# A change to a kernel

A Trainium2 kernel in raw Bass. Each change is traced through the code before it is run; then its result is given, and at the end why.

## The inputs

From the reference program:

~~~python
kernel_name = 'mk_perceiver_d4_seqx_r4_9edc8f'
~~~

The reference program's inputs, by name, type and shape:

~~~text
x: float32 [64, 32, 256]
ctx_1024: float32 [64, 257, 256]
fside_1x1xSxS2_0: float32 [1, 1, 32, 257]
mask_BxS2_ik0: int32 [64, 257]
mask_Bx1x1xS2_bf1: bool [64, 1, 1, 257]
L0_xattn_Wq_c: float32 [256, 256]
L0_xattn_bq_c: float32 [256]
L0_xattn_Wk_s: float32 [256, 256]
L0_xattn_bk_s: float32 [256]
L0_xattn_Wv_s: float32 [256, 256]
L0_xattn_bv_s: float32 [256]
L0_xattn_Wq_s: float32 [256, 256]
L0_xattn_bq_s: float32 [256]
L0_xattn_Wk_c: float32 [256, 256]
L0_xattn_bk_c: float32 [256]
L0_xattn_Wv_c: float32 [256, 256]
L0_xattn_bv_c: float32 [256]
L0_xattn_Wg: float32 [256, 512]
L0_xattn_bg: float32 [256]
L0_attn_w_q: float32 [256, 256]
L0_attn_w_k: float32 [256, 256]
L0_attn_w_v: float32 [256, 256]
L0_attn_w_o: float32 [256, 256]
L0_attn_b_o: float32 [256]
L0_ffn_ln_scale: float32 [256]
L0_ffn_ln_bias: float32 [256]
L0_ffn_attn_w: float32 [256, 256]
L0_ffn_attn_b: float32 [256]
L0_ffn_gate_w: float32 [8, 256]
L0_ffn_w1: float32 [8, 256, 1024]
L0_ffn_b1: float32 [8, 1024]
L0_ffn_w2: float32 [8, 1024, 256]
L0_ffn_b2: float32 [8, 256]
L0_ffn_next_w: float32 [256, 256]
L0_ffn_next_b: float32 [256]
L1_xattn_Wq: float32 [256, 256]
L1_xattn_bq: float32 [256]
L1_xattn_Wk: float32 [256, 256]
L1_xattn_bk: float32 [256]
L1_xattn_Wv: float32 [256, 256]
L1_xattn_bv: float32 [256]
L1_xattn_Wo: float32 [256, 256]
L1_xattn_bo: float32 [256]
L1_attn_Wq: float32 [512, 256]
L1_attn_bq: float32 [512]
L1_attn_Wk: float32 [512, 256]
L1_attn_bk: float32 [512]
L1_attn_Wv: float32 [512, 256]
L1_attn_bv: float32 [512]
L1_attn_Wo: float32 [256, 512]
L1_attn_bo: float32 [256]
L1_ffn_gamma: float32 [256]
L1_ffn_beta: float32 [256]
L1_ffn_w_q: float32 [2048, 256]
L1_ffn_keys: float32 [8, 64, 2, 128]
L1_ffn_key_in: float32 [4096, 256]
L1_ffn_key_out: float32 [4096, 256]
L2_xattn_Wq: float32 [256, 256]
L2_xattn_bq: float32 [256]
L2_xattn_Wk: float32 [256, 256]
L2_xattn_bk: float32 [256]
L2_xattn_Wv: float32 [256, 256]
L2_xattn_bv: float32 [256]
L2_xattn_Wo: float32 [256, 256]
L2_xattn_bo: float32 [256]
L2_attn_q_w: float32 [256, 256]
L2_attn_q_b: float32 [256]
L2_attn_k_w: float32 [256, 256]
L2_attn_k_b: float32 [256]
L2_attn_v_w: float32 [256, 256]
L2_attn_v_b: float32 [256]
L2_attn_o_w: float32 [256, 256]
L2_attn_o_b: float32 [256]
L2_ffn_router_w: float32 [8, 256]
L2_ffn_experts_bias: float32 [8]
L2_ffn_w1: float32 [8, 256, 512]
L2_ffn_w3: float32 [8, 256, 512]
L2_ffn_w2: float32 [8, 512, 256]
L2_ffn_sw1: float32 [1, 256, 512]
L2_ffn_sw3: float32 [1, 256, 512]
L2_ffn_sw2: float32 [1, 512, 256]
L3_xattn_Wq: float32 [256, 16, 16]
L3_xattn_Wk: float32 [256, 16, 16]
L3_xattn_Wv: float32 [256, 16, 16]
L3_xattn_Wo: float32 [16, 16, 256]
L3_attn_W_kqv: float32 [256, 768]
L3_attn_b_kqv: float32 [768]
L3_attn_W_proj: float32 [256, 256]
L3_attn_b_proj: float32 [256]
L3_attn_slopes: float32 [16]
L3_ffn_router_w: float32 [8, 256]
L3_ffn_router_bias: float32 [8]
L3_ffn_sw1: float32 [256, 512]
L3_ffn_sw3: float32 [256, 512]
L3_ffn_sw2: float32 [512, 256]
L3_ffn_ew1: float32 [8, 256, 256]
L3_ffn_ew2: float32 [8, 256, 256]
~~~

## The kernel

This version passes the check below. Parts that the changes do not touch are left out, as marked.

~~~python
from contextlib import ExitStack
import numpy as np
import concourse.bass as bass
from concourse import mybir
from concourse.alu_op_type import AluOpType as ALU
ACT = mybir.ActivationFunctionType
F32 = mybir.dt.float32
BF16 = mybir.dt.bfloat16
I32 = mybir.dt.int32
U8 = mybir.dt.uint8
U32 = mybir.dt.uint32
X = mybir.AxisListType.X
P = 128
D = 256
C = D // P
B = 64
S = 32
KEYS = 257
T = B * S
NT = T // P
BT = P // S
H = 16
HD = D // H
# ... lines 24 to 61 left out
    where, at = {}, 0
# ... lines 63 to 65 left out
    table = np.concatenate([np.asarray(a, np.float32) for a in parts.values()], axis=1)
    return np.ascontiguousarray(table), where, np.stack([lo, hi], axis=1).reshape(-1)
# ... lines 68 to 78 left out
    def table(self, name, rows=P):
        at, n = self.where[name]
        return self.const[0:rows, at:at + n]
# ... lines 82 to 100 left out
    def wait_for_pack(self, engine):
        engine.wait_ge(self.pack_loaded[self.number], 16)
def semaphores(nc, tag, names):
    return {n: nc.alloc_semaphore(f"{tag}_{n}") for n in names.split()}
LN_SEMS = "var_ready stats_ready mean_ready rstd_ready xn_ready"
def wait(engine, sem, n):
    engine.wait_ge(sem, n)
    engine.nop(nofuse=True)
def layer_norm_root(pool, nc, s, n, mean, rstd, minus_half):
    wait(pool, s["mean_ready"], n)
    nc.gpsimd.tensor_scalar(mean[:, 1:2], mean[:, 1:2], EPS, None, ALU.add).then_inc(s["var_ready"], 1)
    pool.wait_ge(s["var_ready"], n)
    nc.gpsimd.tensor_tensor(rstd, mean[:, 1:2], minus_half, ALU.pow).then_inc(s["rstd_ready"], 1)
def after(engine, sem, count, alone=False):
    if isinstance(count, int) and count < 1:
        return
    if alone:
        wait(engine, sem, count)
    else:
        engine.wait_ge(sem, count)
def staged_tiles(engine, turn, count=NT):
# ... lines 122 to 130 left out
def norm_stats(dve, nc, s, n, x_tile, stats, mean):
    nc.vector.bn_stats(stats, x_tile).then_inc(s["stats_ready"], 1)
    wait(dve, s["stats_ready"], n)
    nc.vector.bn_aggr(mean, stats).then_inc(s["mean_ready"], 1)
def normed(dve, nc, s, n, x_tile, xn, mean, rstd):
    dve.wait_ge(s["rstd_ready"], n)
    nc.vector.tensor_scalar(xn, x_tile, mean[:, 0:1], rstd, ALU.subtract, ALU.mult).then_inc(s["xn_ready"], 1)
# ... lines 138 to 140 left out
def self_attention(core, tag, rope=False, alibi=False):
    nc = core.nc
    R, HH = 4, 2
    HE = HD + 1
    QA = 2 if rope else 1
    XA = QA + 1
    with ExitStack() as ctx:
        def sb(name, shape, dt=F32):
            return ctx.enter_context(nc.sbuf_tensor(f"{tag}_{name}", shape, dt))
        def ps(name, shape):
            return ctx.enter_context(nc.psum_tensor(f"{tag}_{name}", shape, F32))
        s = semaphores(nc, tag, LN_SEMS + """ turned xnT_ready qk_ready qkr_ready v_ready
            qT_ready kraw_ready qrot_ready krot_ready k_turned kT_ready q_spread v_spread scores_ready biased_ready
            max_ready shifted_ready exp_ready inv_ready probs_turned o_ready ctx_normed ctxT_ready y_ready x_biased x_done
            cleared filled bias_1 bias_2 q_turned_1 q_turned_2""")
        pack = core.pack(tag)
        wt = {k: pack[k] for k in ("q", "k", "v", "o", "qr", "kr") if k in pack}
        cols = {k: pack[k] for k in ("bq", "bk", "bv", "bqr", "bkr") if k in pack}
# ... lines 159 to 165 stand in the diff
        probsT = sb("probsT", [P, R, BT, S])
        big, rinv = sb("big", [P, R, BT]), sb("rinv", [P, R, 4])
        mixed, ctxT = sb("mixed", [P, R, 4, HD]), sb("ctxT", [P, C, P])
        x_plus_bo = sb("x_plus_bo", [P, D])
        if rope:
            kraw, qrot, krot = sb("kraw", [P, C, P]), sb("qrot", [P, C, P]), sb("krot", [P, C, P])
        if alibi:
            slope = pack["slope"]
            bias = sb("bias", [P, R, S])
        ps_t = ps("ps_t", [P, 2, C, P])
        ps_qk = ps("ps_qk", [P, 2, C, P])
        ps_s = ps("ps_s", [P, R, 512])
        ps_o = ps("ps_o", [P, 512])[:, 0:R * 4 * HE].rearrange("p (r g e) -> p r g e", r=R, g=4)
        ps_y = ps_s[:, R - 1, P:P + D]
        if rope:
            ps_qkr = ps("ps_qkr", [P, 2, C, P])
            ps_v = ps_s[:, 0, P:P + D]
        else:
            ps_v = ps("ps_v", [P, 512])[:, 0:D]
        ps_v = ps_v.rearrange("p (b n) -> p b n", b=BT)
        scored = ps_s[:, :, 0:BT * S].rearrange("p r (b k) -> p r b k", b=BT)
        ident = core.table("ident")
        scores_read = s["biased_ready"] if alibi else s["shifted_ready"]
        block = ctx.enter_context(nc.Block())
        def all_turns(engine, turn):
# ... lines 191 to 198 left out
        def there(i, k):
            return not isinstance(i, int) or 0 <= i + k < NT
        def is_turn(i, k):
            return isinstance(i, int) and i == k
        def by_token(t):
            return t.rearrange("p c (b q) -> p (c b) q", b=BT)
        def turns(name):
            return core.table(name).unsqueeze(1).broadcast_to([P, C * BT, S])
# ... lines 207 to 214 left out
                nc.gpsimd.tensor_tensor(by_token(kraw[:]), by_token(kraw[:]), turns("cosine"), ALU.mult)
# ... lines 216 to 220 left out
                nc.gpsimd.tensor_tensor(kT[:, slot], kraw[:], krot[:], ALU.add).then_inc(s["kT_ready"], 1)
# ... lines 222 to 230 left out
                    nc.gpsimd.tensor_tensor(x_plus_bo[:], core.x[:, i, :], bo[:], ALU.add).then_inc(s["x_biased"], 1)
            all_turns(pool, turn)
        @block.tensor
        def _(pe):
# ... lines 235 to 272 left out
            def queries_and_keys(n, slot):
                after(pe, s["qT_ready"], n - 1)
                after(pe, s["kraw_ready"] if rope else s["kT_ready"], n - 1)
                pe.wait_ge(s["xnT_ready"], n)
                projections(n, slot, ps_qk, "qk", "qk_ready")
# ... lines 278 to 281 left out
            def values(n, slot):
# ... lines 283 to 286 left out
                for b in range(BT):
                    for c in range(C):
                        by_head = wt["v"][:, c, :].rearrange("p (a r h d) -> p a h r d", a=C, r=R, h=HH)
                        for g in range(4):
                            at = slice(32 * g, 32 * g + 32)
                            last = nc.tensor.matmul(ps_v[at, b, :], xnT[:, slot, c, S * b:S * b + S],
                                                    by_head[:, g // HH, g % HH], start=(c == 0), stop=(c == C - 1),
                                                    skip_group_check=True, tile_position=(0, 32 * g))
                last.then_inc(s["v_ready"], 1)
            def weighed_values(n, slot):
                after(pe, s["ctx_normed"], n - 1)
                pe.wait_ge(s["v_spread"], n)
                wait(pe, s["probs_turned"], n)
# ... lines 300 to 304 left out
                last.then_inc(s["o_ready"], 1)
            def output(i, n):
                pe.wait_ge(s["ctxT_ready"], n)
# ... lines 308 to 311 left out
                last.then_inc(s["y_ready"], 1)
            def turn(i, par):
                if is_turn(i, -XA):
                    core.wait_for_pack(pe)
                if there(i, 0):
                    scores(i + 1, par)
                if there(i, -1) or there(i, XA):
# ... lines 319 to 332 stand in the diff
        @block.scalar
        def _(act):
            def kept(dst, src, column):
                if column not in cols:
                    return nc.scalar.copy(dst, src)
# ... lines 338 to 355 stand in the diff
                else:
                    after(act, s["scores_ready"], n - 2)
# ... lines 358 to 364 stand in the diff
                nc.scalar.activation(shifted[:], shifted[:], ACT.Exp).then_inc(s["exp_ready"], 1)
            def spread_values(n, slot):
                after(act, s["o_ready"], n - 2)
                act.wait_ge(s["v_ready"], n)
                for g in range(4):
                    at = slice(32 * g, 32 * g + 32)
                    last = nc.scalar.copy(v_by_head[at, slot, :, :, g, 0:HD],
                                          ps_v[at].rearrange("p b (r d) -> p b r d", r=R))
                last.then_inc(s["v_spread"], 1)
# ... lines 374 to 380 stand in the diff
                if there(i, QA):
                    keep_queries_and_keys(i + QA + 1, (par + QA) % 2)
                if there(i, 1):
# ... lines 384 to 389 stand in the diff
        @block.vector
        def _(dve):
            def fill():
                nc.vector.memset(v_by_head[:], 0.0).then_inc(s["cleared"], 1)
                dve.wait_ge(s["cleared"], 1)
# ... lines 395 to 407 left out
            def norm_context(n):
                dve.wait_ge(s["o_ready"], n)
                nc.vector.reciprocal(rinv[:], ps_o[:, :, :, HD]).then_inc(s["inv_ready"], 1)
                after(dve, s["turned"], n + XA)
                dve.wait_ge(s["inv_ready"], n)
                nc.vector.tensor_tensor(mixed[:], ps_o[:, :, :, 0:HD], rinv[:].unsqueeze(3).broadcast_to([P, R, 4, HD]),
                                        ALU.mult).then_inc(s["ctx_normed"], 1)
            def less_maximum(n):
                dve.wait_ge(s["scores_ready"], n)
# ... lines 417 to 422 left out
                nc.vector.tensor_reduce(big[:], level, X, ALU.max).then_inc(s["max_ready"], 1)
                dve.wait_ge(s["max_ready"], n)
                nc.vector.tensor_tensor(shifted[:], level, big[:].unsqueeze(3).broadcast_to([P, R, BT, S]),
                                        ALU.subtract).then_inc(s["shifted_ready"], 1)
            def turn_probs(n):
                dve.wait_ge(s["exp_ready"], n)
                after(dve, s["o_ready"], n - 1)
                nc.vector.transpose(probsT[:].rearrange("p r b k -> p (r b k)"),
                                    shifted[:].rearrange("p r b k -> p (r b k)")).then_inc(s["probs_turned"], 1)
# ... lines 432 to 448 stand in the diff
                dve.wait_ge(s["y_ready"], n)
                dve.wait_ge(s["x_biased"], n)
                nc.vector.tensor_tensor(core.x[:, i - 1, :], ps_y, x_plus_bo[:], ALU.add).then_inc(s["x_done"], 1)
            def turn(i, par):
                if there(i, -1):
                    norm_context(i)
                if there(i, 0):
                    less_maximum(i + 1)
                if there(i, XA + 1):
# ... lines 458 to 471 stand in the diff
    nc = core.nc
    K2 = KEYS - 1
    R, HH = 4, 2
    with ExitStack() as ctx:
        def sb(name, shape, dt=F32):
            return ctx.enter_context(nc.sbuf_tensor(f"{tag}_{name}", shape, dt))
        def ps(name, shape):
            return ctx.enter_context(nc.psum_tensor(f"{tag}_{name}", shape, F32))
        s = semaphores(nc, tag, LN_SEMS + """ xn_turned xnT_ready q_ready qT_ready q_spread
# ... lines 481 to 486 left out
        pack = core.pack(tag)
        wt, wo = {k: pack[k] for k in "qkv"}, pack["o"]
        cols = {k: pack[k] for k in ("bq", "bk") if k in pack}
# ... lines 490 to 492 left out
        stats, mean, rstd = sb("stats", [P, 6]), sb("mean", [P, 2]), sb("rstd", [P, 1])
        xn, xnT, qT = sb("xn", [P, D]), sb("xnT", [P, C, P]), sb("qT", [P, C, P])
# ... lines 495 to 498 left out
        kT = sb("kT", [P, BT, C, KEYS])
        v = sb("v", [P, BT, 2, D])
        scores = sb("scores", [P, BT, R, KEYS])
        bias = sb("bias", [P, BT, KEYS]) if mask else pack["bias"]
        mask_raw = sb("mask_raw", [P, BT, KEYS], mask_type) if mask else None
        minus_big, rsum, rinv = sb("minus_big", [P, BT, R]), sb("rsum", [P, BT, R]), sb("rinv", [P, BT, R])
        big = sb("big", [P, BT, R])
        share, tail_share = sb("share", [P, 2, R, 32]), sb("tail_share", [P, 2, R, 32])
        shareT = sb("shareT", [P, 2, P])
        probsT = sb("probsT", [P, 2, 2, R, P])
        weighed = sb("weighed", [P, C, HH, S])
        oT = sb("oT", [P, C, BT, S])
        x_plus_bo = sb("x_plus_bo", [P, D])
        ps_s = ps("ps_s", [P, R, 512])
        ps_kv = ps("ps_kv", [P, 2, K2])
        ps_p = ps("ps_p", [P, R, P])
        ps_o, ps_x = ps("ps_o", [P, 512]), ps("ps_x", [P, 512])
        ps_out, ps_share, ps_kt = ps_o[:, 0:P], ps_o[:, P:2 * P], ps_o[:, 256:256 + C * B]
        ps_q, ps_y = ps_x[:, 0:D], ps_x[:, D:2 * D]
        ps_vt = ps_p[0:B].rearrange("p r k -> p (r k)")[:, 0:D]
        ident = core.table("ident")
# ... lines 520 to 592 left out
                            nc.gpsimd.tensor_tensor(x_plus_bo[:], core.x[:, i, :], rows["bo"][:], ALU.add).then_inc(
                                s["x_biased"], 1)
# ... lines 595 to 617 left out
                nc.tensor.transpose(ps_q[:, P:D], xn[:, P:D], ident).then_inc(s["xn_turned"], 1)
# ... lines 619 to 746 left out
            def keep_xnT(n):
                act.wait_ge(s["xn_turned"], n)
                nc.scalar.copy(xnT[:].rearrange("p c n -> p (c n)"), ps_q).then_inc(s["xnT_ready"], 1)
# ... lines 750 to 824 left out
        def _(dve):
# ... lines 826 to 843 left out
                    nc.vector.tensor_tensor(v_tail[:], ps_vt, rows["bv"][0:B], ALU.add).then_inc(s["tail_values"], 1)
# ... lines 845 to 866 left out
                    last = nc.vector.tensor_tensor(v[:, b], ps_kv[:], rows["bv"][:].unsqueeze(1).broadcast_to(
                        [P, 2, D]), ALU.add)
# ... lines 869 to 899 left out
                    nc.vector.tensor_tensor(core.x[:, i, :], ps_y, x_plus_bo[:], ALU.add).then_inc(s["x_done"], 1)
                else:
                    nc.vector.tensor_tensor(core.x[:, i, :], ps_y, core.x[:, i, :], ALU.add).then_inc(s["x_done"], 1)
# ... lines 903 to 932 left out
            maxima((1, 1))
            all_tiles(dve, turn)
            add_output(NT - 1, NT)
def complex_attention(core, tag):
# ... lines 937 to 1120 stand in the diff
    K2 = KEYS - 1
    scale = float(1.0 / np.sqrt(D))
    with ExitStack() as ctx:
        def sb(name, shape, dt=F32):
            return ctx.enter_context(nc.sbuf_tensor(f"{tag}_{name}", shape, dt))
        def ps(name):
            return ctx.enter_context(nc.psum_tensor(f"{tag}_{name}", [P, 512], F32))
        s = semaphores(nc, tag, LN_SEMS + """ cleared sel_loaded ctx_loaded
# ... lines 1129 to 1135 left out
        wt = core.pack(tag)
        wg = wt["Wg"]
        cols = {k: wt[k] for k in ("bq_c", "bk_c", "bk_s", "bq_s")}
        rows = {k: wt[k] for k in ("bv_c", "bv_s", "bg")}
        ctxT = sb("ctxT", [P, C, BT, KEYS])
# ... lines 1141 to 1143 left out
        stats, mean, rstd = sb("stats", [P, 6]), sb("mean", [P, 2]), sb("rstd", [P, 1])
        xn, xnT = sb("xn", [P, D]), sb("xnT", [P, C, P])
        qT, kT, v = sb("qT", [P, C, P]), sb("kT", [P, C, P]), sb("v", [P, D])
# ... lines 1147 to 1158 left out
        ps_t, ps_qk, ps_s1, ps_v, ps_f, ps_sel, ps_x, ps_y = (ps(f"bank{k}") for k in range(8))
        ident = core.table("ident")
# ... lines 1161 to 1183 left out
            def turn(i, now, ahead, ahead2):
                if ahead2:
                    layer_norm_root(pool, nc, s, i + 3, mean[:], rstd[:], core.table("minus_half"))
# ... lines 1187 to 1196 left out
            def chunk(oc):
                return slice(oc * P, oc * P + P)
# ... lines 1199 to 1219 left out
            def values(n):
                after(pe, s["s2c_kept"], n - 1)
                product(ps_v[:, 0:D], lambda c: xnT[:, c, :], lambda c: wt["Wv_c_T"][:, c, :]).then_inc(s["v_ready"], 1)
# ... lines 1223 to 1332 left out
            def keep_xnT(n):
                act.wait_ge(s["xn_turned"], n)
                nc.scalar.copy(xnT[:].rearrange("p c n -> p (c n)"), ps_t[:, 0:D]).then_inc(s["xnT_ready"], 1)
# ... lines 1336 to 1369 left out
            def keep_context(n):
                after(act, s["c2s_ready"], n - 1)
                act.wait_ge(s["pc_turned"], n)
                nc.scalar.copy(pcT[:].rearrange("p c n -> p (c n)"), ps_t[:, D:2 * D]).then_inc(s["pcT_ready"], 1)
# ... lines 1374 to 1425 left out
            def keep_context(n):
                dve.wait_ge(s["rows_loaded"], n * (16 * (BT + 1)))
                after(dve, s["pc_turned"], n - 1)
                dve.wait_ge(s["pc_ready"], n)
                nc.vector.scalar_tensor_tensor(pc[:], ctx_last[:], probs1[:, K2:KEYS], ps_f[:, 0:D], ALU.mult,
                                               ALU.add).then_inc(s["pc_kept"], 1)
# ... lines 1432 to 1438 left out
            def keep_values(n):
                after(dve, s["s2c_ready"], n - 1)
                dve.wait_ge(s["v_ready"], n)
                nc.vector.tensor_tensor(v[:], ps_v[:, 0:D], rows["bv_c"][:], ALU.add).then_inc(s["v_kept"], 1)
# ... lines 1443 to 1466 left out
                nc.vector.tensor_tensor(core.x[:, i, :], core.x[:, i, :], diff[:], ALU.add).then_inc(s["x_done"], 1)
# ... lines 1468 to 1496 left out
def fixed_experts_ffn(core, tag):
    nc = core.nc
    E, HID = 8, 4 * D
    HC = HID // P
    U = NT // E
    N = U * P
    w = "L0_ffn_"
    with ExitStack() as ctx:
        def sb(name, shape, dt=F32):
            return ctx.enter_context(nc.sbuf_tensor(f"{tag}_{name}", shape, dt))
        def ps(name, shape):
            return ctx.enter_context(nc.psum_tensor(f"{tag}_{name}", shape, F32))
# ... lines 1509 to 1511 left out
        turned = [nc.alloc_semaphore(f"{tag}_turned{u}") for u in range(U)]
# ... lines 1513 to 1516 left out
        pack = core.pack(tag)
        attn_w, next_w, next_b = pack["attn_w"], pack["next_w"], pack["next_b"]
        cols = {k: pack[k] for k in ("ln_scale", "ln_bias", "attn_b")}
        w1, w2 = sb("w1", [P, C, HID]), sb("w2", [P, HC, D])
        b1, b2 = sb("b1", [P, HC]), sb("b2", [P, C])
        stats, mean, rstd = sb("stats", [P, 2, U, 6]), sb("mean", [P, 2, U, 2]), sb("rstd", [P, 2, U])
# ... lines 1523 to 1527 left out
        ps_t, ps_a = ps("ps_t", [P, 4, P]), ps("ps_a", [P, C, N])
        ps_h = ps("ps_h", [P, HC // 2, 2, N])
        ps_e, ps_y = ps("ps_e", [P, C, N]), ps("ps_y", [P, U, D])
        ident = core.table("ident")
# ... lines 1532 to 1546 left out
            def turn(e, now, ahead, ahead2):
                if ahead2:
                    for a in range(2):
                        for u in range(U):
                            layer_norm_root(pool, nc, ln[a][u], e + 3, mean[:, a, u], rstd[:, a, u:u + 1],
                                            core.table("minus_half"))
# ... lines 1553 to 1695 left out
            def add_output(e, n):
                dve.wait_ge(s["gelu_ready"], n)
                for u in range(U):
                    last = nc.vector.tensor_tensor(core.x[:, e + E * u, :], core.x[:, e + E * u, :], y[:, u],
                                                   ALU.add)
                last.then_inc(s["x_done"], 1)
# ... lines 1702 to 1721 left out
        for slot in range(2):
# ... lines 1723 to 1725 left out
def normed_features(core, tag, xnT_all, router=None, prefetch=None):
    nc = core.nc
    E = 8
    with ExitStack() as ctx:
        def sb(name, shape, dt=F32):
            return ctx.enter_context(nc.sbuf_tensor(f"{tag}_{name}", shape, dt))
        def ps(name, shape):
            return ctx.enter_context(nc.psum_tensor(f"{tag}_{name}", shape, F32))
        s = semaphores(nc, tag, """stats_ready mean_ready var_ready rstd_ready xn_ready weights_loaded
            xn_turned xnT_ready bank_read logits_ready logits_kept""")
        stats, mean, rstd = sb("stats", [P, NT, 6]), sb("mean", [P, NT, 2]), sb("rstd", [P, NT])
        xn, xnT = sb("xn", [P, 2, D]), sb("xnT", [P, 2, C, P])
        ps_t = ps("ps_t", [P, 2, 512])[:, :, 0:C * P].rearrange("p k (c n) -> p k c n", c=C)
# ... lines 1739 to 1752 left out
        ident = core.table("ident")
# ... lines 1754 to 1766 left out
            nc.gpsimd.tensor_tensor(rstd[:], mean[:, :, 1], core.table("minus_half").broadcast_to([P, NT]),
                                    ALU.pow).then_inc(s["rstd_ready"], 1)
# ... lines 1769 to 1893 left out
def sorted_experts_ffn(core, tag, router, routed, shared, trailing, out=None):
    nc = core.nc
    E = 8
# ... lines 1897 to 1903 left out
    N = len(order)
# ... lines 1905 to 1908 left out
        def sb(name, shape, dt=F32):
            return ctx.enter_context(nc.sbuf_tensor(f"{tag}_{name}", shape, dt))
        def ps(name, shape):
            return ctx.enter_context(nc.psum_tensor(f"{tag}_{name}", shape, F32))
# ... lines 1913 to 1930 left out
        stats, mean, rstd = sb("stats", [P, NT, 6]), sb("mean", [P, NT, 2]), sb("rstd", [P, NT])
# ... lines 1932 to 1961 left out
        limit_at, slot, dump = sb("limit_at", [P, RB]), sb("slot", [P, RB]), sb("dump", [P, RB])
        filled = sb("filled", [P, RB])
        home, home_u = sb("home", [P, RB]), sb("home_u", [P, RB], U32)
        ps_x, ps_g, ps_u = ps("ps_x", [P, 2, 512]), ps("ps_g", [P, 512]), ps("ps_u", [P, 512])
# ... lines 1966 to 1968 left out
        ident = core.table("ident")
# ... lines 1970 to 2057 left out
                nc.tensor.matmul(ps_r[:, at], core.table("earlier"),
                                 chosen_in[:, tiles(g), :].rearrange("p t e -> p (t e)"), start=True, stop=False)
                last = nc.tensor.matmul(ps_r[:, at], core.table("ones"),
                                        earlier_in[:, tiles(g), :].rearrange("p t e -> p (t e)"), start=False, stop=True)
                if g == NG - 1:
                    last = nc.tensor.matmul(ps_r[:, COUNTS], core.table("ones"), earlier_in[:, NT, :], start=True,
                                            stop=True)
# ... lines 2065 to 2140 left out
            def keep_xnT(i):
                act.wait_ge(s["xn_turned"], i + 1)
                after(act, s["logits_ready"], i - 1)
                nc.scalar.copy(xsT[:, i % 2].rearrange("p c n -> p (c n)"), ps_x[:, i % 2, 0:D]).then_inc(
                    s["xnT_ready"], 1)
# ... lines 2146 to 2248 left out
                step(nc.vector.tensor_tensor_scan(ends[:], core.table("ones")[:, 0:E], blocks[:], 0.0, ALU.mult,
                                                  ALU.add), "block_ends")
# ... lines 2251 to 2336 left out
                    nc.vector.tensor_copy(y[:, i % RING, :], ps_d[:, 0:D]).then_inc(s["y_ready"], 1)
# ... lines 2338 to 2410 left out
def fold_keys(core, tag, xnT_all, w_q, keys, loaded, folded, norm_scale, norm_bias):
    nc = core.nc
    PARTS = T // 512
    with ExitStack() as ctx:
        def sb(name, shape, dt=F32):
            return ctx.enter_context(nc.sbuf_tensor(f"{tag}_{name}", shape, dt))
# ... lines 2417 to 2419 left out
        stats, mean, rstd = sb("stats", [P, C, PARTS, 6]), sb("mean", [P, C, 2]), sb("rstd", [P, C])
        shift = sb("shift", [P, C])
        ps_f = ctx.enter_context(nc.psum_tensor(f"{tag}_ps_f", [P, C, 2 * PH * NK], F32))
# ... lines 2423 to 2463 left out
def chosen_units(core, tag, xnT_all, folded, norm_scale, norm_bias):
# ... lines 2465 to 2468 left out
    JS = J // K
    W3 = 3
    with ExitStack() as ctx:
        def sb(name, shape, dt=F32):
            return ctx.enter_context(nc.sbuf_tensor(f"{tag}_{name}", shape, dt))
        def ps(name, shape):
            return ctx.enter_context(nc.psum_tensor(f"{tag}_{name}", shape, F32))
# ... lines 2476 to 2625 left out
            def exps(tile):
                act.wait_ge(s["gap_ready"], tile + 1)
                nc.scalar.activation(gap[:], gap[:], ACT.Exp).then_inc(s["exp_ready"], 1)
# ... lines 2629 to 2786 left out
PACKS = {
    "l0x": [(k, "matrix", "L0_xattn_" + k) for k in ("Wq_c_T", "Wk_c_T", "Wv_c_T", "Wk_s", "Wv_s_T", "Wq_s_T")]
    + [("Wg", "matrix", "L0_xattn_Wg_T")]
    + [(k, "column", "L0_xattn_" + k) for k in ("bq_c", "bk_c", "bk_s", "bq_s")]
    + [(k, "row", "L0_xattn_" + k) for k in ("bv_c", "bv_s", "bg")],
    "l0a": [(k, "matrix", f"L0_attn_w_{k}_T") for k in "qkvo"] + [("bo", "row", "L0_attn_b_o")],
# ... lines 2793 to 2799 stand in the diff
    + [(k + "r", "matrix", f"L2_attn_{k}_w_rot") for k in "qk"]
    + [("b" + k, "column", f"L2_attn_{k}_b") for k in "qkv"]
    + [("b" + k + "r", "column", f"L2_attn_{k}_b_rot") for k in "qk"] + [("bo", "row", "L2_attn_o_b")],
    "l3x": cross_pack("L3_xattn_", "q k v") + [("bias", "tiles", "fside")],
# ... lines 2804 to 2891 left out
def laid_out(inputs):
# ... lines 2893 to 2916 left out
    d["ctx"] = a["ctx_1024"]
    d["ctx_last_by_token"] = np.repeat(a["ctx_1024"][:, KEYS - 1], S, axis=0)
    d["ctx_sel_T"] = context[:, :, rows].reshape(D, -1)
    for n in ("Wq_c", "Wk_c", "Wv_c", "Wv_s", "Wq_s", "Wg"):
# ... lines 2921 to 2928 stand in the diff
    d["mask_bool"] = a["mask_Bx1x1xS2_bf1"].view(np.uint8).reshape(-1)
    d["fside"] = a["fside_1x1xSxS2_0"].reshape(S, KEYS)
    for n in ("L1_xattn_", "L2_xattn_"):
        for k in "qkv":
# ... lines 2933 to 2979 left out
~~~

## The check

Each version is built for the chip and then run in the instruction-level simulator with its race detector on. The run must end, and the outputs must be finite and agree with the reference within bounds. A version can fail by a data race, a semaphore race, a deadlock, NaN or inf, wrong values, a read of memory that it has not written, or a refusal by the build. The simulator fills memory that was never written with NaN and refuses most reads of bytes that still belong to an earlier tile. The race detector takes semaphore waits and drains, with what follows from them, as order. Queue order serves between TensorE's matmuls and transposes, except in the row-tile case below; on another engine it does not order a compute instruction's write after an earlier compute instruction's read, whatever the distance. It also counts as data races, when nothing orders them, two engines on one PSUM bank and 32-partition quadrant, reads included; two matmuls from different row tiles of one tiling mode into one bank and quadrant; and two Pool instructions in which different Q7 cores both read or both write the same 16 partitions, the cores being counted from each operand's start partition. A wait on an engine's compute instruction covers its earlier compute instructions. Most reads of SBUF or PSUM bytes last written under another tensor's name are refused, padding included.

## Change 1, to the kernel above

~~~diff
--- before.py
+++ after.py
@@ -159,7 +159,7 @@
         bo = pack["bo"]
         stats, mean, rstd = sb("stats", [P, 6]), sb("mean", [P, 2]), sb("rstd", [P, 1])
         xn, xnT = sb("xn", [P, D]), sb("xnT", [P, 2, C, P])
-        qT, kT = sb("qT", [P, C, P]), sb("kT", [P, 2, C, P])
+        qT, kT = sb("qT", [P, 2, C, P]), sb("kT", [P, 2, C, P])
         q_by_half = sb("q_by_half", [P, 2, C, BT, HH, S])
         v_by_head = sb("v_by_head", [P, 2, BT, R, 4, HE])
         biased, shifted = sb("biased", [P, R, BT, S]), sb("shifted", [P, R, BT, S])
@@ -319,14 +319,12 @@
                     turn_rows(i)
                 if there(i, QA):
                     queries_and_keys(i + QA + 1, (par + QA) % 2)
-                if not rope and there(i, -1):
+                if there(i, -1):
                     output(i, i)
                 if there(i, 1):
                     values(i + 2, 1 - par)
                 if rope and there(i, QA):
                     rotated(i + QA + 1, (par + QA) % 2)
-                if rope and there(i, -1):
-                    output(i, i)
                 if there(i, 0):
                     weighed_values(i + 1, par)
             all_turns(pe, turn)
@@ -338,18 +336,19 @@
                 for c in range(C):
                     last = nc.scalar.activation(dst[:, c, :], src[:, c, :], ACT.Identity, bias=cols[column][:, c:c + 1])
                 return last
+            def keep_context(i):
+                act.wait_ge(s["turned"], i + XA + 1)
+                after(act, s["y_ready"], i - 1)
+                kept(ctxT[:], ps_t[:, 1], "bv").then_inc(s["ctxT_ready"], 1)
             def keep_rows(i, par):
-                act.wait_ge(s["turned"], i + XA + 1)
-                if there(i, -1):
-                    after(act, s["y_ready"], i - 1)
-                    kept(ctxT[:], ps_t[:, 1], "bv").then_inc(s["ctxT_ready"], 1)
                 if there(i, XA):
+                    act.wait_ge(s["turned"], i + XA + 1)
                     after(act, s["v_ready"], i + XA - 1)
                     nc.scalar.copy(xnT[:, (par + XA) % 2], ps_t[:, 0]).then_inc(s["xnT_ready"], 1)
             def keep_queries_and_keys(n, slot):
                 act.wait_ge(s["qk_ready"], n)
-                after(act, s["q_spread"], n - 1)
-                kept(qT[:], ps_qk[:, 0], "bq").then_inc(s["qT_ready"], 1)
+                after(act, s["q_spread"], n - 2)
+                kept(qT[:, slot], ps_qk[:, 0], "bq").then_inc(s["qT_ready"], 1)
                 if rope:
                     after(act, s["kT_ready"], n - 1)
                     kept(kraw[:], ps_qk[:, 1], "bk").then_inc(s["kraw_ready"], 1)
@@ -358,7 +357,9 @@
                     kept(kT[:, slot], ps_qk[:, 1], "bk").then_inc(s["kT_ready"], 1)
             def keep_rotated(n):
                 act.wait_ge(s["qkr_ready"], n)
+                after(act, s["kT_ready"], n - 1)
                 kept(krot[:], ps_qkr[:, 1], "bkr").then_inc(s["krot_ready"], 1)
+                after(act, s["q_spread"], n - 1)
                 kept(qrot[:], ps_qkr[:, 0], "bqr").then_inc(s["qrot_ready"], 1)
             def exps(n):
                 act.wait_ge(s["shifted_ready"], n)
@@ -374,7 +375,9 @@
             def turn(i, par):
                 if is_turn(i, -XA):
                     core.wait_for_pack(act)
-                if there(i, -1) or there(i, XA):
+                if there(i, -1):
+                    keep_context(i)
+                if not rope:
                     keep_rows(i, par)
                 if there(i, 0):
                     exps(i + 1)
@@ -384,6 +387,8 @@
                     if is_turn(i, -1):
                         act.wait_ge(s["filled"], 1)
                     spread_values(i + 2, 1 - par)
+                if rope:
+                    keep_rows(i, par)
                 if rope and there(i, QA):
                     keep_rotated(i + QA + 1)
             all_turns(act, turn)
@@ -432,17 +437,17 @@
             def spread_queries(n, slot):
                 dve.wait_ge(s["qT_ready"], n)
                 if rope:
-                    nc.vector.tensor_tensor(by_token(qT[:]), by_token(qT[:]), turns("cosine"), ALU.mult)
+                    nc.vector.tensor_tensor(by_token(qT[:, slot]), by_token(qT[:, slot]), turns("cosine"), ALU.mult)
                     dve.wait_ge(s["qrot_ready"], n)
                     nc.vector.tensor_tensor(by_token(qrot[:]), by_token(qrot[:]), turns("sine"), ALU.mult).then_inc(
                         s["q_turned_1"], 1)
                     dve.wait_ge(s["q_turned_1"], n)
-                    nc.vector.tensor_tensor(qT[:], qT[:], qrot[:], ALU.add).then_inc(s["q_turned_2"], 1)
+                    nc.vector.tensor_tensor(qT[:, slot], qT[:, slot], qrot[:], ALU.add).then_inc(s["q_turned_2"], 1)
                     dve.wait_ge(s["q_turned_2"], n)
                 after(dve, s["scores_ready"], n - 2)
                 nc.vector.tensor_tensor(
                     q_by_half[:, slot].rearrange("p c b h q -> p (c b) h q"),
-                    by_token(qT[:]).unsqueeze(2).broadcast_to([P, C * BT, HH, S]),
+                    by_token(qT[:, slot]).unsqueeze(2).broadcast_to([P, C * BT, HH, S]),
                     core.table("half_of_feature").unsqueeze(1).unsqueeze(3).broadcast_to([P, C * BT, HH, S]),
                     ALU.mult).then_inc(s["q_spread"], 1)
             def add_output(i, n):
@@ -458,14 +463,18 @@
                     norm_stats(dve, nc, s, i + XA + 2, core.x[:, i + XA + 1, :], stats[:], mean[:])
                 if there(i, 0):
                     turn_probs(i + 1)
+                if rope and there(i, -1):
+                    add_output(i, i)
+                if rope and there(i, QA - 1):
+                    spread_queries(i + QA, (par + QA - 1) % 2)
                 if there(i, XA + 1):
                     after(dve, s["turned"], i + XA + 1)
                     normed(dve, nc, s, i + XA + 2, core.x[:, i + XA + 1, :], xn[:], mean[:], rstd[:])
                 if is_turn(i, -XA - 1):
                     fill()
-                if there(i, QA):
+                if not rope and there(i, QA):
                     spread_queries(i + QA + 1, (par + QA) % 2)
-                if there(i, -1):
+                if not rope and there(i, -1):
                     add_output(i, i)
             all_turns(dve, turn)
 def cross_attention(core, tag, mask=None, mask_type=None):
@@ -937,184 +946,241 @@
     nc = core.nc
     E = 2 * D
     CE = E // P
+    AHEAD = 3
     scale = 1.0 / np.sqrt(D)
     with ExitStack() as ctx:
         def sb(name, shape, dt=F32):
             return ctx.enter_context(nc.sbuf_tensor(f"{tag}_{name}", shape, dt))
         def ps(name, shape):
             return ctx.enter_context(nc.psum_tensor(f"{tag}_{name}", shape, F32))
-        s = semaphores(nc, tag, LN_SEMS + """ cleared xn_turned xnT_ready q_ready k_ready v_ready
-            qT_ready kT_ready v_kept scores_ready max_ready bias_ready exp_ready inv_ready probs_ready probs_turned
-            o_ready oT_ready y_ready x_biased x_done""")
+        s = semaphores(nc, tag, LN_SEMS + """ bv_spread m_ready n_ready vectors_ready output_bias_ready m_kept n_kept
+            vectors_kept output_bias xn_turned xnT_ready t_ready tT_ready z_ready z_kept scores_ready max_ready bias_ready
+            exp_ready probs_turned inv_ready y_ready x_biased x_done""")
         pack = core.pack(tag)
-        wt, wo = {k: pack[k] for k in "qkv"}, pack["o"]
-        cols, bo = {k: pack[k] for k in ("bq", "bk", "bv")}, pack["bo"]
+        wq, wk, wv, wo = (pack[k] for k in "qkvo")
+        bq, bk, bv, bo = (pack["b" + k] for k in "qkvo")
         stats, mean, rstd = sb("stats", [P, 6]), sb("mean", [P, 2]), sb("rstd", [P, 1])
-        xn, xnT = sb("xn", [P, D]), sb("xnT", [P, C, P])
-        qT, kT, v = sb("qT", [P, CE, P]), sb("kT", [P, CE, P]), sb("v", [P, E])
+        m, n_vo = sb("m", [P, C, D]), sb("n_vo", [P, C, D])
+        u, w = sb("u", [P, C]), sb("w", [P, C, S])
+        bias_product = sb("bias_product", [1, S])
+        bv_rows, output_bias = sb("bv_rows", [P, CE, P]), sb("output_bias", [P, D])
+        xn, xnT = sb("xn", [P, D]), sb("xnT", [P, 2, C, P])
+        tT, z = sb("tT", [P, C, P]), sb("z", [P, 2, D])
         big, minus_big = sb("big", [P, 1]), sb("minus_big", [P, 1])
         rsum, rinv = sb("rsum", [P, 1]), sb("rinv", [P, 1])
-        probs, probsT = sb("probs", [P, S]), sb("probsT", [P, P])
-        oT = sb("oT", [P, CE, P])
+        probs, probsT = sb("probs", [P, S]), sb("probsT", [P, S])
         x_plus_bo = sb("x_plus_bo", [P, D])
-        ps_t, ps_q, ps_k = ps("ps_t", [P, D]), ps("ps_q", [P, CE, P]), ps("ps_k", [P, CE, P])
-        ps_v, ps_s, ps_o, ps_y = ps("ps_v", [P, E]), ps("ps_s", [P, S]), ps("ps_o", [P, CE, P]), ps("ps_y", [P, D])
+        ps_t, ps_q, ps_z = ps("ps_t", [P, 512])[:, 0:D], ps("ps_q", [P, 512])[:, 0:D], ps("ps_z", [P, 512])[:, 0:D]
+        ps_q = ps_q.rearrange("p (c n) -> p c n", c=C)
+        ps_s, ps_y = ps("ps_s", [P, 512])[:, 0:S], ps("ps_y", [P, 512])[:, 0:D]
+        ps_m, ps_n, ps_b = ps("ps_m", [P, C, D]), ps("ps_n", [P, C, D]), ps("ps_b", [P, 512])
+        ps_u, ps_w = ps_b[:, 0:C], ps_b[:, C:C + C * S].rearrange("p (c n) -> p c n", c=C)
+        ps_c, ps_bo = ps_b[0:1, 128:128 + S], ps_b[:, D:2 * D]
         ident = core.table("ident")
         block = ctx.enter_context(nc.Block())
+        def all_turns(engine, turn):
+            steady = NT - 2 - AHEAD
+            for i in range(-AHEAD, 2):
+                turn(i, i % 2)
+            with engine.Fori(0, steady // 2) as g:
+                turn(g * 2 + 2, 0)
+                turn(g * 2 + 3, 1)
+            for i in range(2 + steady // 2 * 2, NT):
+                turn(i, i % 2)
+        def there(i, k):
+            return not isinstance(i, int) or 0 <= i + k < NT
+        def is_turn(i, k):
+            return isinstance(i, int) and i == k
+        def batches():
+            return [(b, slice(S * b, S * b + S)) for b in range(BT)]
         @block.sync
         def _(sp):
             core.load_packs(sp)
         @block.gpsimd
         def _(pool):
-            def turn(i, now, ahead, ahead2):
-                if ahead and not now:
-                    core.wait_for_pack(pool)
-                if ahead2:
-                    layer_norm_root(pool, nc, s, i + 3, mean[:], rstd[:], core.table("minus_half"))
-                if now:
+            def turn(i, par):
+                if there(i, 3):
+                    layer_norm_root(pool, nc, s, i + 4, mean[:], rstd[:], core.table("minus_half"))
+                if there(i, 0):
+                    if is_turn(i, 0):
+                        pool.wait_ge(s["output_bias"], 1)
                     after(pool, s["x_done"], i)
-                    nc.gpsimd.tensor_tensor(x_plus_bo[:], core.x[:, i, :], bo[:], ALU.add).then_inc(s["x_biased"], 1)
-            staged_tiles(pool, turn)
+                    nc.gpsimd.tensor_tensor(x_plus_bo[:], core.x[:, i, :], output_bias[:], ALU.add).then_inc(
+                        s["x_biased"], 1)
+            all_turns(pool, turn)
         @block.tensor
         def _(pe):
+            def over_features(dst, lhsT, rhs):
+                for e in range(CE):
+                    last = nc.tensor.matmul(dst, lhsT(e), rhs(e), start=(e == 0), stop=(e == CE - 1))
+                return last
+            def chunk(c):
+                return slice(c * P, c * P + P)
+            def products():
+                for c in range(C):
+                    last = over_features(ps_m[:, c, :], lambda e: wq[:, e, chunk(c)], lambda e: wk[:, e, :])
+                last.then_inc(s["m_ready"], 1)
+                for c in range(C):
+                    over_features(ps_u[:, c:c + 1], lambda e: wk[:, e, chunk(c)], lambda e: bq[:, e:e + 1])
+                    over_features(ps_w[:, c, :], lambda e: wq[:, e, chunk(c)],
+                                  lambda e: bk[:, e:e + 1].broadcast_to([P, S]))
+                last = over_features(ps_c, lambda e: bq[:, e:e + 1], lambda e: bk[:, e:e + 1].broadcast_to([P, S]))
+                last.then_inc(s["vectors_ready"], 1)
+                for c in range(C):
+                    last = over_features(ps_n[:, c, :], lambda e: wv[:, e, chunk(c)], lambda e: wo[:, e, :])
+                last.then_inc(s["n_ready"], 1)
+            def output_bias_product():
+                pe.wait_ge(s["bv_spread"], 1)
+                pe.wait_ge(s["vectors_kept"], 1)
+                over_features(ps_bo, lambda e: bv_rows[:, e, :], lambda e: wo[:, e, :]).then_inc(
+                    s["output_bias_ready"], 1)
             def turn_xn(n):
                 after(pe, s["xnT_ready"], n - 1)
                 pe.wait_ge(s["xn_ready"], n)
                 for c in range(C):
-                    last = nc.tensor.transpose(ps_t[:, c * P:c * P + P], xn[:, c * P:c * P + P], ident)
+                    last = nc.tensor.transpose(ps_t[:, chunk(c)], xn[:, chunk(c)], ident)
                 last.then_inc(s["xn_turned"], 1)
-            def queries_and_keys(n):
+            def projections(n, slot):
                 pe.wait_ge(s["xnT_ready"], n)
-                for k, dst in (("q", ps_q), ("k", ps_k)):
-                    after(pe, s[k + "T_ready"], n - 1)
-                    for oc in range(CE):
-                        for c in range(C):
-                            last = nc.tensor.matmul(dst[:, oc, :], wt[k][:, c, oc * P:oc * P + P], xnT[:, c, :],
-                                                    start=(c == 0), stop=(c == C - 1))
-                    last.then_inc(s[k + "_ready"], 1)
-            def values(n):
-                after(pe, s["v_kept"], n - 1)
-                for c in range(C):
-                    last = nc.tensor.matmul(ps_v[:], xnT[:, c, :], wt["v"][:, c, :], start=(c == 0), stop=(c == C - 1))
-                last.then_inc(s["v_ready"], 1)
-            def scores(n):
+                after(pe, s["tT_ready"], n - 1)
+                for oc in range(C):
+                    for c in range(C):
+                        last = nc.tensor.matmul(ps_q[:, oc, :], m[:, c, chunk(oc)], xnT[:, slot, c, :],
+                                                start=(c == 0), stop=(c == C - 1))
+                last.then_inc(s["t_ready"], 1)
+                after(pe, s["z_kept"], n - 1)
+                for c in range(C):
+                    last = nc.tensor.matmul(ps_z, xnT[:, slot, c, :], n_vo[:, c, :], start=(c == 0), stop=(c == C - 1))
+                last.then_inc(s["z_ready"], 1)
+            def scores(n, slot):
                 after(pe, s["exp_ready"], n - 1)
-                pe.wait_ge(s["qT_ready"], n)
-                wait(pe, s["kT_ready"], n)
-                for b in range(BT):
-                    at = slice(S * b, S * b + S)
-                    for c in range(CE):
-                        last = nc.tensor.matmul(ps_s[at, :], qT[:, c, at], kT[:, c, at],
-                                                start=(c == 0), stop=(c == CE - 1))
+                pe.wait_ge(s["tT_ready"], n)
+                nc.tensor.matmul(ps_s, core.table("ones")[0:1, :], bias_product[:], start=True, stop=False,
+                                 skip_group_check=True)
+                for c in range(C):
+                    for b, at in batches():
+                        nc.tensor.matmul(ps_s[at, :], xnT[:, slot, c, at], w[:, c, :], start=False, stop=False,
+                                         skip_group_check=True, tile_position=(0, S * b))
+                for c in range(C):
+                    for b, at in batches():
+                        last = nc.tensor.matmul(ps_s[at, :], tT[:, c, at], xnT[:, slot, c, at], start=False,
+                                                stop=(c == C - 1), skip_group_check=True, tile_position=(0, S * b))
                 last.then_inc(s["scores_ready"], 1)
-            def weighed_values(n):
-                pe.wait_ge(s["v_kept"], n)
-                pe.wait_ge(s["probs_turned"], n)
-                after(pe, s["oT_ready"], n - 1)
-                for c in range(CE):
-                    last = nc.tensor.matmul(ps_o[:, c, :], v[:, c * P:c * P + P], probsT[:], start=True, stop=True)
-                last.then_inc(s["o_ready"], 1)
-            def output(n):
+            def weighed_rows(n, slot):
                 after(pe, s["x_done"], n - 1)
-                pe.wait_ge(s["oT_ready"], n)
-                for c in range(CE):
-                    last = nc.tensor.matmul(ps_y[:], oT[:, c, :], wo[:, c, :], start=(c == 0), stop=(c == CE - 1))
+                pe.wait_ge(s["z_kept"], n)
+                wait(pe, s["probs_turned"], n)
+                for b, at in batches():
+                    last = nc.tensor.matmul(ps_y[at, :], probsT[at, :], z[at, slot, :], start=True, stop=True,
+                                            tile_position=(S * b, S * b))
                 last.then_inc(s["y_ready"], 1)
-            def turn(i, now, ahead, ahead2):
-                if ahead and not now:
+            def turn(i, par):
+                if is_turn(i, -AHEAD):
                     core.wait_for_pack(pe)
-                if now:
-                    scores(i + 1)
-                if ahead:
-                    queries_and_keys(i + 2)
-                if now:
-                    weighed_values(i + 1)
-                if ahead:
-                    values(i + 2)
-                if ahead2:
+                    products()
+                if there(i, 0):
+                    scores(i + 1, par)
+                if there(i, 2):
                     turn_xn(i + 3)
-                if now:
-                    output(i + 1)
-            staged_tiles(pe, turn)
+                if is_turn(i, -2):
+                    output_bias_product()
+                if there(i, 1):
+                    if is_turn(i, -1):
+                        pe.wait_ge(s["m_kept"], 1)
+                        pe.wait_ge(s["n_kept"], 1)
+                    projections(i + 2, 1 - par)
+                if there(i, 0):
+                    weighed_rows(i + 1, par)
+            all_turns(pe, turn)
         @block.scalar
         def _(act):
-            def keep_xnT(n):
-                after(act, s["v_ready"], n - 1)
+            def keep_products():
+                act.wait_ge(s["m_ready"], 1)
+                nc.scalar.copy(m[:], ps_m[:]).then_inc(s["m_kept"], 1)
+            def keep_xnT(n, slot):
+                after(act, s["scores_ready"], n - 2)
                 act.wait_ge(s["xn_turned"], n)
-                nc.scalar.copy(xnT[:].rearrange("p c n -> p (c n)"), ps_t[:]).then_inc(s["xnT_ready"], 1)
-            def keep_queries_and_keys(n):
+                nc.scalar.copy(xnT[:, slot].rearrange("p c n -> p (c n)"), ps_t).then_inc(s["xnT_ready"], 1)
+            def exps(n):
+                after(act, s["inv_ready"], n - 1)
+                act.wait_ge(s["bias_ready"], n)
+                nc.scalar.activation(probs[:], ps_s, ACT.Exp, bias=minus_big[:], scale=float(scale),
+                                     accum_out=rsum[:]).then_inc(s["exp_ready"], 1)
+            def keep_t(n):
                 after(act, s["scores_ready"], n - 1)
-                for k, dst, src in (("q", qT, ps_q), ("k", kT, ps_k)):
-                    act.wait_ge(s[k + "_ready"], n)
-                    for c in range(CE):
-                        last = nc.scalar.activation(dst[:, c, :], src[:, c, :], ACT.Identity,
-                                                    bias=cols["b" + k][:, c:c + 1])
-                    last.then_inc(s[k + "T_ready"], 1)
-            def exps(n):
-                act.wait_ge(s["bias_ready"], n)
-                nc.scalar.activation(probs[:], ps_s[:], ACT.Exp, bias=minus_big[:], scale=float(scale),
-                                     accum_out=rsum[:]).then_inc(s["exp_ready"], 1)
-            def keep_context(n):
-                after(act, s["y_ready"], n - 1)
-                act.wait_ge(s["o_ready"], n)
-                for c in range(CE):
-                    last = nc.scalar.activation(oT[:, c, :], ps_o[:, c, :], ACT.Identity, bias=cols["bv"][:, c:c + 1])
-                last.then_inc(s["oT_ready"], 1)
-            def turn(i, now, ahead, ahead2):
-                if ahead and not now:
+                act.wait_ge(s["t_ready"], n)
+                for c in range(C):
+                    last = nc.scalar.activation(tT[:, c, :], ps_q[:, c, :], ACT.Identity, bias=u[:, c:c + 1])
+                last.then_inc(s["tT_ready"], 1)
+            def keep_z(n, slot):
+                after(act, s["y_ready"], n - 2)
+                act.wait_ge(s["z_ready"], n)
+                nc.scalar.copy(z[:, slot, :], ps_z).then_inc(s["z_kept"], 1)
+            def turn(i, par):
+                if is_turn(i, -AHEAD):
                     core.wait_for_pack(act)
-                if now:
+                    keep_products()
+                if there(i, 2):
+                    keep_xnT(i + 3, par)
+                if there(i, 0):
                     exps(i + 1)
-                if ahead:
-                    keep_queries_and_keys(i + 2)
-                if now:
-                    keep_context(i + 1)
-                if ahead2:
-                    keep_xnT(i + 3)
-            staged_tiles(act, turn)
+                if is_turn(i, -1):
+                    act.wait_ge(s["vectors_kept"], 1)
+                if there(i, 1):
+                    keep_t(i + 2)
+                    keep_z(i + 2, 1 - par)
+            all_turns(act, turn)
         @block.vector
         def _(dve):
-            nc.vector.memset(probsT[:], 0.0).then_inc(s["cleared"], 1)
-            dve.wait_ge(s["cleared"], 1)
+            def spread_bv():
+                nc.vector.tensor_copy(bv_rows[:], bv.unsqueeze(2).broadcast_to([P, CE, P])).then_inc(s["bv_spread"], 1)
+            def keep_products():
+                dve.wait_ge(s["vectors_ready"], 1)
+                nc.vector.tensor_copy(bias_product[:], ps_c)
+                nc.vector.tensor_copy(u[:], ps_u)
+                nc.vector.tensor_copy(w[:], ps_w).then_inc(s["vectors_kept"], 1)
+                dve.wait_ge(s["n_ready"], 1)
+                nc.vector.tensor_copy(n_vo[:], ps_n[:]).then_inc(s["n_kept"], 1)
+            def keep_output_bias():
+                dve.wait_ge(s["output_bias_ready"], 1)
+                nc.vector.tensor_tensor(output_bias[:], ps_bo, bo, ALU.add).then_inc(s["output_bias"], 1)
             def maxima(n):
                 dve.wait_ge(s["scores_ready"], n)
-                nc.vector.tensor_reduce(big[:], ps_s[:], X, ALU.max, negate=True).then_inc(s["max_ready"], 1)
+                nc.vector.tensor_reduce(big[:], ps_s, X, ALU.max, negate=True).then_inc(s["max_ready"], 1)
                 dve.wait_ge(s["max_ready"], n)
                 nc.vector.tensor_scalar(minus_big[:], big[:], float(scale), None, ALU.mult).then_inc(s["bias_ready"], 1)
-            def probabilities(n):
+            def turn_probs(n):
                 dve.wait_ge(s["exp_ready"], n)
+                after(dve, s["y_ready"], n - 1)
+                nc.vector.transpose(probsT[:], probs[:]).then_inc(s["probs_turned"], 1)
+                after(dve, s["x_done"], n - 1)
                 nc.vector.reciprocal(rinv[:], rsum[:]).then_inc(s["inv_ready"], 1)
-                dve.wait_ge(s["inv_ready"], n)
-                nc.vector.tensor_scalar(probs[:], probs[:], rinv[:], None, ALU.mult).then_inc(s["probs_ready"], 1)
-                dve.wait_ge(s["probs_ready"], n)
-                after(dve, s["o_ready"], n - 1)
-                for b in range(BT):
-                    at = slice(S * b, S * b + S)
-                    last = nc.vector.transpose(probsT[at, at], probs[at, :])
-                last.then_inc(s["probs_turned"], 1)
-            def keep_values(n):
-                dve.wait_ge(s["v_ready"], n)
-                after(dve, s["o_ready"], n - 1)
-                nc.vector.tensor_copy(v[:], ps_v[:]).then_inc(s["v_kept"], 1)
             def add_output(i, n):
                 dve.wait_ge(s["y_ready"], n)
                 dve.wait_ge(s["x_biased"], n)
-                nc.vector.tensor_tensor(core.x[:, i, :], ps_y[:], x_plus_bo[:], ALU.add).then_inc(s["x_done"], 1)
-            def turn(i, now, ahead, ahead2):
-                if now:
+                dve.wait_ge(s["inv_ready"], n)
+                nc.vector.scalar_tensor_tensor(core.x[:, i, :], ps_y, rinv[:], x_plus_bo[:], ALU.mult,
+                                               ALU.add).then_inc(s["x_done"], 1)
+            def turn(i, par):
+                if there(i, 0):
                     maxima(i + 1)
-                if ahead2:
-                    norm_stats(dve, nc, s, i + 3, core.x[:, i + 2, :], stats[:], mean[:])
-                if now:
-                    probabilities(i + 1)
-                if ahead2:
-                    after(dve, s["xn_turned"], i + 2)
-                    normed(dve, nc, s, i + 3, core.x[:, i + 2, :], xn[:], mean[:], rstd[:])
-                if ahead:
-                    keep_values(i + 2)
-                if now:
+                if there(i, 3):
+                    norm_stats(dve, nc, s, i + 4, core.x[:, i + 3, :], stats[:], mean[:])
+                if there(i, 0):
+                    turn_probs(i + 1)
+                if there(i, 3):
+                    after(dve, s["xn_turned"], i + 3)
+                    normed(dve, nc, s, i + 4, core.x[:, i + 3, :], xn[:], mean[:], rstd[:])
+                if is_turn(i, -AHEAD):
+                    core.wait_for_pack(dve)
+                    spread_bv()
+                if is_turn(i, -2):
+                    keep_products()
+                if is_turn(i, -1):
+                    keep_output_bias()
+                if there(i, 0):
                     add_output(i, i + 1)
-            staged_tiles(dve, turn)
+            all_turns(dve, turn)
 SEL = 2 * S
 def gated_cross_attention(core, tag):
     nc = core.nc
@@ -2793,7 +2859,7 @@
     "l0f": [(k, "matrix", f"L0_ffn_{k}_T") for k in ("attn_w", "next_w")]
     + [(k, "column", "L0_ffn_" + k) for k in ("ln_scale", "ln_bias", "attn_b")] + [("next_b", "row", "L0_ffn_next_b")],
     "l1x": cross_pack("L1_xattn_"),
-    "l1a": [(k, "matrix", f"L1_attn_W{k}_T") for k in "qkvo"]
+    "l1a": [(k, "matrix", f"L1_attn_W{k}") for k in "qkv"] + [("o", "matrix", "L1_attn_Wo_T")]
     + [("b" + k, "column", "L1_attn_b" + k) for k in "qkv"] + [("bo", "row", "L1_attn_bo")],
     "l2x": cross_pack("L2_xattn_"),
     "l2a": [(k, "matrix", f"L2_attn_{k}_w_T") for k in "qkvo"]
@@ -2921,8 +2987,7 @@
         d[f"L0_xattn_{n}_T"] = a["L0_xattn_" + n].T
     for n in ("Wk_s", "bv_c", "bv_s", "bg"):
         d["L0_xattn_" + n] = a["L0_xattn_" + n]
-    for n in ("Wq", "Wk", "Wv", "Wo"):
-        d[f"L1_attn_{n}_T"] = a["L1_attn_" + n].T
+    d["L1_attn_Wo_T"] = a["L1_attn_Wo"].T
     d["L1_attn_bo"] = a["L1_attn_bo"]
     d["ctx_tail"] = context[:, :, KEYS - 1]
     d["mask_int"] = a["mask_BxS2_ik0"].reshape(-1)
~~~

### Trace

1. The diff in order.
 - `self_attention`: `qT` gains two slots (+1 KiB).
 - PE runs `output` before `values` for rope too.
 - ACT splits `keep_context` from `keep_rows`; rope runs `keep_rows` late. `q_spread` wait becomes n-2, and `keep_rotated` gains two waits.
 - DVE indexes `qT` by slot; rope runs `add_output` and `spread_queries` earlier, the latter one turn later in tile terms.
 - `complex_attention` is rewritten: products `m`, `n_vo`, vectors `u`, `w`, `bias_product`, `output_bias`, slots for `xnT` and `z`, AHEAD 3, new semaphores and banks.
 - `l1a` pack and `laid_out`: natural Wq, Wk, Wv, transposed Wo only.

2. Rope `qT` slots. ACT in turn i keeps n=i+3 in slot (i+2)%2. DVE spreads n=i+2 in slot `(par + QA - 1) % 2` = (i+1)%2 = (n-1)%2, which matches. First: i=-1 gives n=1, slot 0. Last: i=NT-2=14 gives n=16. Overwriting slot for n needs n-2's spread done: `after(act, s["q_spread"], n - 2)`.

3. Are the single buffers `qrot`, `krot`, `kraw` safe? `qrot` n waits q_spread n-1, whose DVE instruction follows the `qrot` add. `krot` waits kT_ready n-1, the Pool add that reads it last. `kraw` keeps its kT_ready wait. Closed by the two added lines.

4. Does the new rope order deadlock? In turn i, DVE `add_output(i)` waits y_ready i. PE reaches `output(i)` after `queries_and_keys(i+3)`, which needs qT_ready i+2 and xnT_ready i+3, both from ACT's turn i-1. ctxT_ready i is ACT's first work of turn i, needing turned i+4, from `turn_rows(i)`; its xn_ready i+4 came from DVE's turn i-1. DVE then spreads i+2, using qrot_ready i+2 from ACT's turn i-1. ACT's `keep_rotated(i+3)` finally waits q_spread i+2, which hangs on none of ACT's own later work. PE `scores(i+2)` needs q_spread i+2, met in DVE's turn i. No cycle.

5. Rope `keep_rows` late: xnT n=i+4 waits v_ready i+2, and `values(i+2)` follows `queries_and_keys(i+2)` and `rotated(i+2)` of the turn before, so the readers of that slot are done. `ps_t` is one bank: may `turn_rows(i+1)` overwrite it while ACT still reads? Its waits are in the omitted lines. ACT still reads the context before the row, so an xnT_ready wait would cover both; the printed lines do not decide it.

6. `output` moved: `ps_y` is bank 3 of `ps_s`, rope `ps_v` is bank 0. The output body's bank wait is omitted; the non-rope path already issued it here against the same `ps_y`. DVE reading bank 3 beside `values` in bank 0 is no bank conflict.

7. PSUM of `complex_attention`: `ps_t`, `ps_q`, `ps_z`, `ps_s`, `ps_y`, `ps_m`, `ps_n`, `ps_b`, each 2 KiB: eight banks, exactly full. In `ps_b`, u, w and c groups run to their stop one after another; the Trainium skill's PSUM page says `first_mm` clears bits, not data, so finished columns survive. `ps_bo` is written after vectors_kept, so DVE has left the bank.

8. Algebra: `m` = Wq^T Wk with d1 on partitions; t[d2] = sum m[d1,d2] x[d1] plus u = Wk^T bq. The w matmul adds x_q·Wq^T bk along each row, and the K=1 matmul adds bq·bk. `n_vo` = Wv^T Wo^T by chunks; z = xn·n_vo. The bv term goes through `bv_rows` into `output_bias`; since the normalised probabilities sum to 1, adding it after the `rinv` multiply is right.

9. `scores` flags: the K=1 matmul with `start=True` covers 128 partitions × 32 columns, clears all four quadrants and sets them. Later matmuls use start=False and accumulate. Its row tile is of another tiling mode than the K=128 ones, issued on one queue. `weighed_rows` uses tile (32b,32b) in quadrant b only, so different row tiles never share a quadrant.

10. Prologue. Turn -3: DVE norms tile 1, spreads bv; PE makes products; ACT keeps m. Turn -2: PE transposes tile 1; DVE normed(2) waits xn_turned 1, then copies the vectors and n; PE waits vectors_kept. Turn -1: PE waits m_kept, n_kept and projects n=1; ACT has waited vectors_kept before reading `u`; DVE adds the output bias. Turn 0: scores(1), exps(1), weighed_rows(1). PE waited vectors_kept before it reads `bias_product` and `w`; that wait on the third DVE copy covers the first two. Every producer comes in an earlier or same turn ahead of its waiter.

11. Slots. Turn i: scores(i+1, par), projections(i+2, 1-par), keep_xnT(i+3, par). The last waits scores_ready i+1; projections(i+1) is earlier on PE. z slot n waits y_ready n-2. `tT` single waits scores_ready n-1. Loop: steady 11, five trips cover turns 2..11, then 12..15; turn 11 touches tile 14, turn 12 tile 15.

12. Is `mean` overwritten under `normed(n-1)`, now that normed runs one tile ahead of the scores? Queue order would not serve. `wait(dve, s["stats_ready"], n)` before `bn_aggr` waits on a DVE instruction later than that read, so it covers it. `stats` is covered through rstd_ready n-1.

13. `probs` and `rsum` for n wait inv_ready n-1; the transpose precedes the reciprocal. `rinv` waits x_done n-1. `minus_big` n follows scores_ready n, which follows exp_ready n-1. `ps_s` passes DVE, ACT, PE by bias_ready and exp_ready. `ps_y` rewrite waits x_done n-1. `x_plus_bo` waits x_done i.

14. Operands: `scalar_tensor_tensor` has one PSUM tensor, one SBUF tensor and one pointer scalar. The VectorE transpose of [128,32] gives four 32×32 blocks, matching `probsT[at]`. Pool touches SBUF only and no longer reads the pack, so its removed pack wait guards nothing.

15. Host side: the pack now asks for `L1_attn_Wq`, `Wk`, `Wv` untransposed. Each stays 1024 floats per partition as [P,4,256]. Where `d` gets those names is in omitted lines; the removed loop made only `_T` names. Undecided by what is printed.

16. Forecast: no printed line leaves a race, cycle or wrong sum. The riskiest access is `bn_aggr` rewriting `mean`, closed by the stats_ready wait; next is ACT's late read of `ps_t`, whose guard is omitted. A pass is expected.

Verdict before the run: it passes the check (chance of passing: 80 in 100).

### Result

The version passed the check. It also gave the right result on a Trainium2 chip.

## Why change 1 passed

A near version failed with a data race:

~~~text
PsumBankConflict: PSUM bank conflict (core 0): DVE READ(l1a_ps_b) and the earlier Activation READ(l1a_ps_b) both use PSUM bank 7, partitions 0-31, and nothing orders them: the earlier instruction is Activation instruction #1116 and engine DVE is only synchronized with Activation instructions through #1114.
Prior Instruction I-5327 : ACT TensorCopy wait:S[l1a_vectors_ready]>=1 out=[dt.float32@l1a_u_set:[[2, 128], [1, 2]]] in=[dt.float32@l1a_ps_b_set:[[512, 128], [1, 2]]]  update:S[l1a_vectors_kept]++1
Current Instruction I-5463 : DVE TensorCopy wait:S[l1a_vectors_ready]>=1 out=[dt.float32@l1a_bias_product_set:[[32, 1], [1, 32]]] in=[dt.float32@l1a_ps_b_set+128:[[512, 1], [1, 32]]] 
~~~

From that version to this one:

~~~diff
--- before.py
+++ after.py
@@ -1032,5 +1032,5 @@
             def output_bias_product():
                 pe.wait_ge(s["bv_spread"], 1)
-                pe.wait_ge(s["vectors_kept"], 2)
+                pe.wait_ge(s["vectors_kept"], 1)
                 over_features(ps_bo, lambda e: bv_rows[:, e, :], lambda e: wo[:, e, :]).then_inc(
                     s["output_bias_ready"], 1)
@@ -1070,5 +1070,5 @@
                 after(pe, s["x_done"], n - 1)
                 pe.wait_ge(s["z_kept"], n)
-                pe.wait_ge(s["probs_turned"], n)
+                wait(pe, s["probs_turned"], n)
                 for b, at in batches():
                     last = nc.tensor.matmul(ps_y[at, :], probsT[at, :], z[at, slot, :], start=True, stop=True,
@@ -1098,6 +1098,4 @@
                 act.wait_ge(s["m_ready"], 1)
                 nc.scalar.copy(m[:], ps_m[:]).then_inc(s["m_kept"], 1)
-                act.wait_ge(s["vectors_ready"], 1)
-                nc.scalar.copy(u[:], ps_u).then_inc(s["vectors_kept"], 1)
             def keep_xnT(n, slot):
                 after(act, s["scores_ready"], n - 2)
@@ -1127,4 +1125,6 @@
                 if there(i, 0):
                     exps(i + 1)
+                if is_turn(i, -1):
+                    act.wait_ge(s["vectors_kept"], 1)
                 if there(i, 1):
                     keep_t(i + 2)
@@ -1138,4 +1138,5 @@
                 dve.wait_ge(s["vectors_ready"], 1)
                 nc.vector.tensor_copy(bias_product[:], ps_c)
+                nc.vector.tensor_copy(u[:], ps_u)
                 nc.vector.tensor_copy(w[:], ps_w).then_inc(s["vectors_kept"], 1)
                 dve.wait_ge(s["n_ready"], 1)
~~~

It holds because `ps_b` never has two unordered readers. `ps_u`, `ps_w`, `ps_c` and `ps_bo` are all views of that one bank. After `vectors_ready`, DVE alone makes the three copies: `bias_product`, then `nc.vector.tensor_copy(u[:], ps_u)`, then `w`, which increments `vectors_kept`. PE waits `vectors_kept` at 1 before it writes `ps_bo`. ACT takes `u` from SBUF after `act.wait_ge(s["vectors_kept"], 1)`.

In the near version ACT copied `ps_u` itself. Its read I-5327 and DVE's read of `ps_c`, I-5463, both waited only `vectors_ready` at 1. PE's wait for `vectors_kept` at 2 ordered both engines before `ps_bo`, but not against each other. The message names this pair, on bank 7, partitions 0-31.

The columns differ, and both accesses are reads. The rule that counts is bank and quadrant: the check states it and the message applies it. The Trainium skill's page on PSUM says that ScalarE-read with VectorE-read on one bank and quadrant raises `PSUM_COLLISION` on trn2, and readers mostly get wrong data. The near version on a chip: not run. The `probs_turned` hunk does not bear on this pair.

The trace in hindsight. Step 7 came nearest: it saw that the vectors and `ps_bo` share `ps_b` and that PE waits until "DVE has left the bank". It never asked whether a second engine reads the bank beside DVE, which is the real risk; step 10 only notes that ACT waits `vectors_kept` before reading `u`. Step 16 named `mean` as riskiest instead.

Step 12 is false in "normed runs one tile ahead of the scores": turn i norms n = i+4 and scores n = i+1, three ahead, where the old code was two ahead. Its closing line still holds.

Steps 5, 6 and 15 rested on left-out lines: the `ps_t` guard, the bank wait in `output`, and the names of the untransposed weights. The check's pass shows no fault there in the simulator.

To carry over. When several small PSUM results are packed into one bank, list every engine that reads any column of it and find the wait between each pair, reads against reads included. A later wait for both does not order them with each other.
